# The completion count for context moves in the last attention unit

A Trainium2 kernel in raw Bass, reviewed for correctness before it was run.

## The reference

~~~python
import numpy as np
import jax
import jax.numpy as jnp
def _softmax(x, axis=-1):
    return jax.nn.softmax(x, axis=axis)
def _gelu(x):
    return jax.nn.gelu(x, approximate=True)
def _silu(x):
    return jax.nn.silu(x)
def _sigmoid(x):
    return jax.nn.sigmoid(x)
def _layernorm(x, axis=-1, eps=1e-05):
    m = jnp.mean(x, axis=axis, keepdims=True)
    v = jnp.var(x, axis=axis, keepdims=True)
    return (x - m) / jnp.sqrt(v + eps)
def _scatter_add(tgt, idx, src, axis=0):
    return tgt.at[idx].add(src)
def _segment_sum(src, seg, n):
    return jax.ops.segment_sum(src, seg, n)
kernel_name = 'mk_seq_preln_d1_jaxref_r8_5134b7'
def setup_inputs(seed: int=0):
    np.random.seed(seed)
    _w = jnp.asarray
    def _L0_attn_setup():
        import jax, jax.numpy as jnp
        from jax import lax
        import numpy as np
        B, T, C = (8, 256, 128)
        ATT_SCALE = 1.0
        LN_EPS = 1e-05
        def _layernorm(x, g, b):
            mu = jnp.mean(x, axis=-1, keepdims=True)
            var = jnp.mean(jnp.square(x - mu), axis=-1, keepdims=True)
            return (x - mu) * lax.rsqrt(var + LN_EPS) * g + b
        def _wkv_scan(k, v, td):
            kT = jnp.swapaxes(k, 0, 1)
            vT = jnp.swapaxes(v, 0, 1)
            def step(carry, kv):
                num, den = carry
                kt, vt = kv
                den = den * td + kt
                num = num * td + kt * vt
                return ((num, den), num / (den + 1e-08))
            z = jnp.zeros((k.shape[0], k.shape[2]), dtype=k.dtype)
            _, wkvT = lax.scan(step, (z, z), (kT, vT))
            return jnp.swapaxes(wkvT, 0, 1)
        def _reference_tuple_inner(x, time_decay, time_mix_k, time_mix_v, time_mix_r, Wk, Wv, Wr, Wo, ln_g, ln_b):
            x = _layernorm(x, ln_g, ln_b)
            last_x = jnp.pad(x[:, :-1], ((0, 0), (1, 0), (0, 0)))
            k = (x * time_mix_k + last_x * (1.0 - time_mix_k)) @ Wk.T
            v = (x * time_mix_v + last_x * (1.0 - time_mix_v)) @ Wv.T
            r = (x * time_mix_r + last_x * (1.0 - time_mix_r)) @ Wr.T
            k = k * ATT_SCALE
            td = jnp.exp(time_decay)
            wkv = _wkv_scan(jnp.exp(k), v, td)
            out = jax.nn.sigmoid(r) * wkv @ Wo.T
            new_state = x[:, -1:]
            return (out, new_state)
        key = jax.random.key(seed)
        ks = jax.random.split(key, 10)
        scale = 1.0 / np.sqrt(C)
        x = jax.random.normal(ks[0], (B, T, C), dtype=jnp.float32)
        Wk = jax.random.normal(ks[1], (C, C), dtype=jnp.float32) * scale
        Wv = jax.random.normal(ks[2], (C, C), dtype=jnp.float32) * scale
        Wr = jax.random.normal(ks[3], (C, C), dtype=jnp.float32) * scale
        Wo = jax.random.normal(ks[4], (C, C), dtype=jnp.float32) * scale
        decay_init = jnp.linspace(0.1, 0.45, C, dtype=jnp.float32)
        time_decay = jnp.log(decay_init / (1.0 - decay_init))
        time_mix_k = jax.random.uniform(ks[5], (1, 1, C), dtype=jnp.float32) * 0.375
        time_mix_v = jax.random.uniform(ks[6], (1, 1, C), dtype=jnp.float32) * 0.5
        time_mix_r = jax.random.uniform(ks[7], (1, 1, C), dtype=jnp.float32) * 0.375
        ln_g = jnp.ones((C,), dtype=jnp.float32)
        ln_b = jnp.zeros((C,), dtype=jnp.float32)
        return {'x': x, 'time_decay': time_decay, 'time_mix_k': time_mix_k, 'time_mix_v': time_mix_v, 'time_mix_r': time_mix_r, 'Wk': Wk, 'Wv': Wv, 'Wr': Wr, 'Wo': Wo, 'ln_g': ln_g, 'ln_b': ln_b}
    _L0_attn_in = _L0_attn_setup()
    def _L0_ffn_setup():
        import jax, jax.numpy as jnp
        import numpy as np
        NUM_NOD = 6
        MAX_PREV = 5
        NUM_EDGE = 20
        D = 128
        H = 8
        LN_EPS = 1e-06
        def _layernorm(x, g, b):
            mu = jnp.mean(x, axis=-1, keepdims=True)
            var = jnp.mean(jnp.square(x - mu), axis=-1, keepdims=True)
            return (x - mu) * jax.lax.rsqrt(var + LN_EPS) * g + b
        def _mha(q, k, v, wq, wk, wv, wo):
            B, S, d = q.shape
            dh = d // H
            qh = (q @ wq).reshape(B, S, H, dh)
            kh = (k @ wk).reshape(B, S, H, dh)
            vh = (v @ wv).reshape(B, S, H, dh)
            scores = jnp.einsum('bqhd,bkhd->bhqk', qh, kh) / jnp.sqrt(jnp.asarray(dh, q.dtype))
            attn = jax.nn.softmax(scores, axis=-1)
            ctx = jnp.einsum('bhqk,bkhd->bqhd', attn, vh).reshape(B, S, d)
            return ctx @ wo
        key = jax.random.key(seed)
        ks = jax.random.split(key, 12)
        B, S = (8, 128)
        scale = 1.0 / np.sqrt(D)
        return {'inputs': jax.random.normal(ks[0], (B, S, D), jnp.float32), 'ew': jax.random.uniform(ks[1], (NUM_NOD, 3), jnp.float32), 'act_w': jax.random.uniform(ks[2], (NUM_NOD,), jnp.float32), 'We': jax.random.normal(ks[3], (NUM_EDGE, D, D), jnp.float32) * scale, 'be': jnp.zeros((NUM_EDGE, D), jnp.float32), 'Wq': jax.random.normal(ks[4], (NUM_NOD, D, D), jnp.float32) * scale, 'Wk': jax.random.normal(ks[5], (NUM_NOD, D, D), jnp.float32) * scale, 'Wv': jax.random.normal(ks[6], (NUM_NOD, D, D), jnp.float32) * scale, 'Wo': jax.random.normal(ks[7], (NUM_NOD, D, D), jnp.float32) * scale, 'ln_g': jnp.ones((D,), jnp.float32), 'ln_b': jnp.zeros((D,), jnp.float32)}
    _L0_ffn_in = _L0_ffn_setup()
    _d = {'L0_attn_x': _L0_attn_in['x'], 'L0_attn_time_decay': _L0_attn_in['time_decay'], 'L0_attn_time_mix_k': _L0_attn_in['time_mix_k'], 'L0_attn_time_mix_v': _L0_attn_in['time_mix_v'], 'L0_attn_time_mix_r': _L0_attn_in['time_mix_r'], 'L0_attn_Wk': _L0_attn_in['Wk'], 'L0_attn_Wv': _L0_attn_in['Wv'], 'L0_attn_Wr': _L0_attn_in['Wr'], 'L0_attn_Wo': _L0_attn_in['Wo'], 'L0_attn_ln_g': _L0_attn_in['ln_g'], 'L0_attn_ln_b': _L0_attn_in['ln_b'], 'L0_ffn_ew': _L0_ffn_in['ew'], 'L0_ffn_act_w': _L0_ffn_in['act_w'], 'L0_ffn_We': _L0_ffn_in['We'], 'L0_ffn_be': _L0_ffn_in['be'], 'L0_ffn_Wq': _L0_ffn_in['Wq'], 'L0_ffn_Wk': _L0_ffn_in['Wk'], 'L0_ffn_Wv': _L0_ffn_in['Wv'], 'L0_ffn_Wo': _L0_ffn_in['Wo'], 'L0_ffn_ln_g': _L0_ffn_in['ln_g'], 'L0_ffn_ln_b': _L0_ffn_in['ln_b']}
    _x0 = _d['L0_attn_x']
    _d['L0_attn_x'] = jax.random.normal(jax.random.fold_in(jax.random.key(seed), 1), (4, 1024, 128), dtype=_x0.dtype)
    del _x0
    return _d
def reference(L0_attn_x, L0_attn_time_decay, L0_attn_time_mix_k, L0_attn_time_mix_v, L0_attn_time_mix_r, L0_attn_Wk, L0_attn_Wv, L0_attn_Wr, L0_attn_Wo, L0_attn_ln_g, L0_attn_ln_b, L0_ffn_ew, L0_ffn_act_w, L0_ffn_We, L0_ffn_be, L0_ffn_Wq, L0_ffn_Wk, L0_ffn_Wv, L0_ffn_Wo, L0_ffn_ln_g, L0_ffn_ln_b):
    def _L0_attn_ref(x, time_decay, time_mix_k, time_mix_v, time_mix_r, Wk, Wv, Wr, Wo, ln_g, ln_b):
        import jax, jax.numpy as jnp
        from jax import lax
        import numpy as np
        B, T, C = (8, 256, 128)
        ATT_SCALE = 1.0
        LN_EPS = 1e-05
        def _layernorm(x, g, b):
            mu = jnp.mean(x, axis=-1, keepdims=True)
            var = jnp.mean(jnp.square(x - mu), axis=-1, keepdims=True)
            return (x - mu) * lax.rsqrt(var + LN_EPS) * g + b
        def _wkv_scan(k, v, td):
            kT = jnp.swapaxes(k, 0, 1)
            vT = jnp.swapaxes(v, 0, 1)
            def step(carry, kv):
                num, den = carry
                kt, vt = kv
                den = den * td + kt
                num = num * td + kt * vt
                return ((num, den), num / (den + 1e-08))
            z = jnp.zeros((k.shape[0], k.shape[2]), dtype=k.dtype)
            _, wkvT = lax.scan(step, (z, z), (kT, vT))
            return jnp.swapaxes(wkvT, 0, 1)
        def _reference_tuple_inner(x, time_decay, time_mix_k, time_mix_v, time_mix_r, Wk, Wv, Wr, Wo, ln_g, ln_b):
            x = _layernorm(x, ln_g, ln_b)
            last_x = jnp.pad(x[:, :-1], ((0, 0), (1, 0), (0, 0)))
            k = (x * time_mix_k + last_x * (1.0 - time_mix_k)) @ Wk.T
            v = (x * time_mix_v + last_x * (1.0 - time_mix_v)) @ Wv.T
            r = (x * time_mix_r + last_x * (1.0 - time_mix_r)) @ Wr.T
            k = k * ATT_SCALE
            td = jnp.exp(time_decay)
            wkv = _wkv_scan(jnp.exp(k), v, td)
            out = jax.nn.sigmoid(r) * wkv @ Wo.T
            new_state = x[:, -1:]
            return (out, new_state)
        return _reference_tuple_inner(x, time_decay, time_mix_k, time_mix_v, time_mix_r, Wk, Wv, Wr, Wo, ln_g, ln_b)[0]
    def _L0_ffn_ref(inputs, ew, act_w, We, be, Wq, Wk, Wv, Wo, ln_g, ln_b):
        import jax, jax.numpy as jnp
        import numpy as np
        NUM_NOD = 6
        MAX_PREV = 5
        NUM_EDGE = 20
        D = 128
        H = 8
        LN_EPS = 1e-06
        def _layernorm(x, g, b):
            mu = jnp.mean(x, axis=-1, keepdims=True)
            var = jnp.mean(jnp.square(x - mu), axis=-1, keepdims=True)
            return (x - mu) * jax.lax.rsqrt(var + LN_EPS) * g + b
        def _mha(q, k, v, wq, wk, wv, wo):
            B, S, d = q.shape
            dh = d // H
            qh = (q @ wq).reshape(B, S, H, dh)
            kh = (k @ wk).reshape(B, S, H, dh)
            vh = (v @ wv).reshape(B, S, H, dh)
            scores = jnp.einsum('bqhd,bkhd->bhqk', qh, kh) / jnp.sqrt(jnp.asarray(dh, q.dtype))
            attn = jax.nn.softmax(scores, axis=-1)
            ctx = jnp.einsum('bhqk,bkhd->bqhd', attn, vh).reshape(B, S, d)
            return ctx @ wo
        nodes = {-1: inputs}
        lind = 0
        for c in range(NUM_NOD):
            nsrc = min(c + 1, MAX_PREV)
            snode = c - nsrc
            eq, ek, ev = (lind + nsrc - 1, lind, lind + nsrc // 2)
            in_q, in_k, in_v = (c - 1, snode, snode + nsrc // 2)
            q = ew[c, 0] * (nodes[in_q] @ We[eq] + be[eq])
            k = ew[c, 1] * (nodes[in_k] @ We[ek] + be[ek])
            v = ew[c, 2] * (nodes[in_v] @ We[ev] + be[ev])
            o = _mha(q, k, v, Wq[c], Wk[c], Wv[c], Wo[c])
            nodes[c] = act_w[c] * o + q
            lind += nsrc
        out = nodes[NUM_NOD - 1]
        return _layernorm(out, ln_g, ln_b)
    x = L0_attn_x
    x = x + _L0_attn_ref(_layernorm(x, axis=-1), L0_attn_time_decay, L0_attn_time_mix_k, L0_attn_time_mix_v, L0_attn_time_mix_r, L0_attn_Wk, L0_attn_Wv, L0_attn_Wr, L0_attn_Wo, L0_attn_ln_g, L0_attn_ln_b)
    x = x + _L0_ffn_ref(_layernorm(x, axis=-1), L0_ffn_ew, L0_ffn_act_w, L0_ffn_We, L0_ffn_be, L0_ffn_Wq, L0_ffn_Wk, L0_ffn_Wv, L0_ffn_Wo, L0_ffn_ln_g, L0_ffn_ln_b)
    return x
_drawn_inputs = setup_inputs
def setup_inputs(seed=0):
    import zlib
    import numpy as np
    out = dict(_drawn_inputs(seed))
    spreads = {'L0_attn_ln_g': (1.0, 0.2),
     'L0_attn_ln_b': (0.0, 0.1),
     'L0_ffn_be': (0.0, 0.1),
     'L0_ffn_ln_g': (1.0, 0.2),
     'L0_ffn_ln_b': (0.0, 0.1)}
    factors = {'L0_attn_time_mix_k': 2.954,
     'L0_attn_time_mix_r': 3.765,
     'L0_ffn_Wq': 64.0,
     'L0_ffn_Wk': 64.0}
    for name, (base, spread) in spreads.items():
        noise = np.random.default_rng([zlib.crc32(name.encode()), seed]).standard_normal(out[name].shape)
        drawn = base * np.exp(spread * noise) if base else spread * noise
        out[name] = jnp.asarray(drawn.astype(out[name].dtype))
    for name, factor in factors.items():
        out[name] = (out[name] * factor).astype(out[name].dtype)
    return out
~~~

## The kernel before

This version deadlocked:

~~~text
DeadlockException: Deadlock detected!
simulate(): machine quiescent with 19 timeline(s) still parked — deadlock:
  core 0 I-17808: parked on DeviceAcquire { device: Engine { engine: PE, component: WAIT_STAGE }, role: OTHER, parts: DeviceParts { mask: 65535, mode: 0 } }
  core 0 I-17808: parked on SemWait { wait: SyncWait { sync_type: semaphore, id: 131, ant_name: Some("a_exp"), wait_mode: sem_ge_imm, wait_value: Some(3045), wait_reg: None }, receive_overhead_ns: 29 }
  core 0 I-17810: parked on DeviceAcquire { device: Engine { engine: PE, component: WAIT_STAGE }, role: OTHER, parts: DeviceParts { mask: 65535, mode: 0 } }
  core 0 I-26596: parked on SemWait { wait: SyncWait { sync_type: semaphore, id: 211, ant_name: Some("d_ctx0"), wait_mode: sem_ge_imm, wait_value: Some(3808), wait_reg: None }, receive_overhead_ns: 4 }
  core 0 I-34570: parked on SemWait { wait: SyncWait { sync_type: semaphore, id: 211, ant_name: Some("d_ctx0"), wait_mode: sem_ge_imm, wait_value: Some(3936), wait_reg: None }, receive_overhead_ns: 7 }
  core 0 I-34572: parked on DeviceAcquire { device: Engine { engine: DVE, component: WAIT_STAGE }, role: OTHER, parts: DeviceParts { mask: 65535, mode: 0 } }
  core 0 I-34574: parked on DeviceAcquire { device: Engine { engine: DVE, component: WAIT_STAGE }, role: OTHER, parts: DeviceParts { mask: 65535, mode: 0 } }
  core 0 I-34575: parked on DeviceAcquire { device: Engine { engine: DVE, component: WAIT_STAGE }, role: OTHER, parts: DeviceParts { mask: 65535, mode: 0 } }
[cut]
~~~

Parts that the change does not touch are left out, as marked.

~~~python
from contextlib import ExitStack
import concourse.bass as bass
from concourse import mybir
F32 = mybir.dt.float32
BF16 = mybir.dt.bfloat16
ALU = mybir.AluOpType
ACT = mybir.ActivationFunctionType
AX_X = mybir.AxisListType.X
P = 128
BANK = 512
NODES = 6
MAX_PREV = 5
H = 8
VW = 32
HG = P // VW
LOOKAHEAD = 14
E_SLOTS = 10
Q_SLOTS = (0, 1, 2, 0, 1, 0)
K_SLOTS = (0, 1, 0, 1, 0, 2)
LN_EPS = 1e-5
LN_EPS_OUT = 1e-6
WKV_EPS = 1e-8
# ... lines 23 to 34 left out
def build(nc, x, time_decay, mix_k, mix_v, mix_r, Wk, Wv, Wr, Wo, ln_g, ln_b, ew, act_w, We, be,
          fWq, fWk, fWv, fWo, fln_g, fln_b, out):
    B, S, D = x.shape
    DH = D // H
    NCH = S // P
    NHALF = S // BANK
    CPB = BANK // P
    NR = HG * CPB
    UNITS = NODES * B
    GPU = (H // HG) * NHALF
    UC = GPU * NCH
    GROUPS = UNITS * GPU
    STEPS = UNITS * UC
    SPLIT = DH * len(Q_SLOTS)
    AUG = SPLIT + 3
    EXP_SCALE = DH ** -0.5
    SPILLED = NODES - 3
    LAST = UNITS - 1
    LAST_STEP = STEPS + 2 * NCH
    ctx = ExitStack()
    with ctx:
        def sb(name, shape, dt=F32):
            return ctx.enter_context(nc.sbuf_tensor(name, shape, dt))
        def dram(name, shape, dt=F32):
            return nc.dram_tensor(name, shape, dt, kind="Internal").ap()
        def sem(name):
            return ctx.enter_context(nc.semaphore(name))
# ... lines 62 to 107 left out
        bank = [ctx.enter_context(nc.psum_tensor(f"bank{i}", [P, BANK], F32)) for i in range(8)]
        ST_BANKS, MAX_BANKS, CTX_BANK, MISC = (0, 1, 2), (3, 4, 5), 6, 7
# ... lines 110 to 129 left out
        C_TD, C_MIX, C_OMM, C_LNG, C_LNB = 0, 1, 4, 7, 8
        C_EW, C_ACTW, C_BQ, C_BK = 9, 27, 33, 39
# ... lines 132 to 134 left out
        WE_KV, W_KV, W_TIME = 0, 2 * NODES, 4 * NODES
        we_t = k_aug_f[:, 0, :].rearrange("p (n d) -> p n d", d=D)
        NE = We.shape[0]
# ... lines 138 to 140 left out
        DMA = 16
        TIME_LOADS = 4 + 1 + 3 + 2
        WEIGHT_LOADS = 2 + 1 + 3 * NODES + 4 + 2
        AUG_LOADS_K = len(ascending_runs(K_SLOTS))
        AUG_LOADS_Q = len(ascending_runs(Q_SLOTS))
        AUG_ALL = DMA * (AUG_LOADS_K + AUG_LOADS_Q)
# ... lines 147 to 157 left out
        EARLY = 4
# ... lines 159 to 167 left out
        MIX_STAGES = 18
        EARLY_AT = ((0, 0), (1, 2), (2, 6), (3, 8))
        WEIGHTS_AT, UNIT0_AT = 8, 2 + MIX_STAGES
        FOLDS_AT = UNIT0_AT + 3 - NODES
        TURNS = 8 + MIX_STAGES + 1
        LATE_AT = ((4, -13), (5, 6), (6, 25), (7, 44))
# ... lines 174 to 180 left out
        def tensor_program(e):
# ... lines 182 to 379 left out
            for s in range(-LOOKAHEAD, LAST_STEP):
                for j in range(HG):
                    n = HG * s + j
                    if 0 <= s < STEPS:
                        G, chunk = divmod(s, NCH)
                        u, g = divmod(G, GPU)
                        hg, qh = divmod(g, NHALF)
                        h = hg * HG + j
# ... lines 388 to 399 left out
                    if m < GROUPS * NCH * HG:
                        G, t = divmod(m, NCH * HG)
                        u, g = divmod(G, GPU)
                        hg, qh = divmod(g, NHALF)
                        row, kh = divmod(t, NHALF)
# ... lines 405 to 416 left out
                        ring += 1
                    if j % 2:
                        stages(s, j // 2)
                        G = (s + LOOKAHEAD - 1) // NCH
                        if j == 3 and s % NCH == 2 and 0 <= G < GROUPS:
                            i = MAX_BANKS[ring % 3]
                            e.wait_ge(v_mx, ring - 2)
                            e.wait_ge(v_cmb, G + 1)
                            e.transpose(bank[i][0:NR, 0:P], max_col[:, G % 2, :], ident[:, :]).then_inc(p_mx, 1)
                            ring += 1
                z = s - 1
                if 0 <= z < STEPS:
                    G, chunk = divmod(z, NCH)
                    u, g = divmod(G, GPU)
                    hg = g // NHALF
                    e.wait_ge(a_exp, HG * z + HG)
                    if chunk == 0:
                        if g == 0:
                            e.wait_ge(v_v, 2 * u + 2)
                            if u < 2:
                                e.wait_ge(g_vones, u + 1)
                        if G > 0:
                            e.wait_ge(a_cv, G)
                    for j in range(HG):
                        done = e.matmul(bank[CTX_BANK][j * VW:(j + 1) * VW, :], v_aug[:, u % 2, chunk, hg * HG + j, :],
                                        e_ring[:, (HG * z + j) % E_SLOTS, :], start=(chunk == 0), stop=(chunk == NCH - 1))
                    done.then_inc(p_ctx, 1)
        def scalar_program(e):
            def mix(i, k):
                y, ek, ekv, er, num = mixing_sets[i]
                xT = mixing_xTs[i]
                if k == TURN:
                    e.wait_ge(p_mt, i + 1)
                    e.wait_ge(v_pad, i + 1)
                    e.activation(xT[:, 1:BANK + 1], bank[where["turn", i]][:, :], ACT.Identity,
                                 bias=col[:, C_LNB:C_LNB + 1], scale=col[:, C_LNG:C_LNG + 1]).then_inc(a_xT, 1)
                if k == PROJ_K:
                    e.wait_ge(p_mk, i + 1)
                    e.activation(ek, bank[where["k", i]][:, :], ACT.Exp).then_inc(a_ek, 1)
                if k == PROJ_R:
                    e.wait_ge(p_mr, i + 1)
                    e.activation(er, bank[where["r", i]][:, :], ACT.Exp, scale=-1.0).then_inc(a_er, 1)
                if k == DEN and i < EARLY:
                    e.wait_ge(a_er, i + 1)
                    e.activation(er, er, ACT.Copy, bias=1.0).then_inc(a_r1, 1)
                if k == TURN2:
                    e.wait_ge(p_mt2, i + 1)
                    e.activation(node_ring[:, i // 2, 0, half_of(i % 2)], bank[where["turn2", i]][:, :],
                                 ACT.Copy).then_inc(a_node, 1)
            def replicate_bias(c):
                ev = node_sources(c)[0][2]
                if c == 0:
                    e.wait_ge(a_be, 1)
                e.activation(we_t[:, 12 + c, :], be_cols[:, ev:ev + 1].to_broadcast([P, P]), ACT.Copy).then_inc(a_rep, 1)
            def fold(c):
                eq = node_sources(c)[0][0]
                ewq, ewk, ewv = (col[:, C_EW + 3 * c + i:C_EW + 3 * c + i + 1] for i in range(3))
                bk = bank[where["fold", c]]
                if c == 0:
                    e.wait_ge(d_weights, DMA * WEIGHT_LOADS)
                e.activation(w_edge_q[:, c, :], w_edge_q[:, c, :], ACT.Copy, scale=ewq)
                e.activation(w_o[:, c, :], w_o[:, c, :], ACT.Copy, scale=col[:, C_ACTW + c:C_ACTW + c + 1])
                e.activation(col[:, C_BQ + c:C_BQ + c + 1], be_cols[:, eq:eq + 1], ACT.Copy, scale=ewq)
                e.wait_ge(p_fold, c + 1)
                e.activation(w_k_fold[:, c, :], bk[:, 0:P], ACT.Copy, scale=ewk)
                e.activation(w_v_fold[:, c, :], bk[:, P:2 * P], ACT.Copy, scale=ewv)
                e.activation(v_bias[:, c, :], bk[:, 2 * P:3 * P], ACT.Copy, scale=ewv)
                e.activation(col[:, C_BK + c:C_BK + c + 1], bk[:, 3 * P:3 * P + 1], ACT.Copy, scale=ewk).then_inc(a_fold, 1)
            def evict_q(u, hf):
                c, b = divmod(u, B)
                e.wait_ge(p_q, 2 * u + hf + 1)
                if c == 0:
                    e.wait_ge(d_x2_out[b], DMA * NHALF)
                    e.wait_ge(a_fold, 1)
                elif c < NODES - 1:
                    e.wait_ge(d_spill[b], DMA * c)
                e.activation(node_ring[:, b, (c + 1) % 2, half_of(hf)], bank[where["q", u, hf]][:, :], ACT.Identity,
                             bias=col[:, C_BQ + c:C_BQ + c + 1]).then_inc(a_q, 1)
            def evict_head_k(u, hf):
                c, _ = divmod(u, B)
                e.wait_ge(p_kh, 2 * u + hf + 1)
                if u > 0:
                    e.wait_ge(d_part_k, DMA * u)
                else:
                    e.wait_ge(a_fold, 1)
                e.activation(k_part[:, 0, half_of(hf)], bank[where["kh", u, hf]][:, :], ACT.Identity,
                             bias=col[:, C_BK + c:C_BK + c + 1]).then_inc(a_k1, 1)
            def evict_head_q(u, hf):
                e.wait_ge(p_qh, 2 * u + hf + 1)
                if u > 0:
                    e.wait_ge(d_part_q, DMA * u)
                e.activation(q_part[:, 0, half_of(hf)], bank[where["qh", u, hf]][:, :], ACT.Copy).then_inc(a_q1, 1)
            def second_k(u, hf):
                e.wait_ge(v_kr, 2 * u + hf + 1)
                e.activation(k_part[:, 1, half_of(hf)], rest[:, half_of(hf)], ACT.Copy).then_inc(a_k2, 1)
            def second_q(u, hf):
                e.wait_ge(v_qr, 2 * u + hf + 1)
                e.activation(q_part[:, 1, half_of(hf)], rest[:, half_of(hf)], ACT.Copy).then_inc(a_q2, 1)
            def final_turn(u, hf):
                b = u % B
                e.wait_ge(p_ft, 2 * b + hf + 1)
                if b > 0:
                    e.wait_ge(d_out, DMA * b)
                e.activation(last_y[:, half_of(hf)], bank[MISC][:, :], ACT.Copy).then_inc(a_ft, 1)
            def last_turn(hf):
                e.wait_ge(p_last, 2 * hf + 2)
                if hf == 0:
                    e.wait_ge(d_out, DMA * (B - 1))
                e.activation(last_y[:, half_of(hf)], bank[MISC][:, :], ACT.Copy).then_inc(a_last, 1)
            def stages(s, half):
                u, r = divmod(s, UC)
                nxt, prev = u + 1, u - 1
                if 1 <= nxt < UNITS:
                    k = r - shift_of(nxt)
                    if half == 0:
                        if k in (0, 1):
                            evict_q(nxt, k)
                        if k in (2, 3):
                            evict_head_k(nxt, k - 2)
                        if k in (5, 6):
                            evict_head_q(nxt, k - 5)
                    if k == 4:
                        second_k(nxt, half)
                    if k == 7:
                        second_q(nxt, half)
                if 0 <= prev < LAST and half == 0 and prev // B == NODES - 1 and r in (15, 16):
                    final_turn(prev, r - 15)
                if (s, half) == (STEPS, 0):
                    last_turn(0)
                if (s, half) == (STEPS + 6, 0):
                    last_turn(1)
                if half == 1:
                    for i, k in late_stages(s):
                        mix(i, k)
            e.wait_ge(d_time, DMA * TIME_LOADS)
            e.activation(col[:, C_TD:C_TD + 1], col[:, C_TD:C_TD + 1], ACT.Exp).then_inc(a_td, 1)
            e.wait_ge(p_wt, 1)
            e.wait_ge(v_omm, 1)
            bk = bank[where["time"]]
            for n in range(3):
                for k, cc in enumerate((C_MIX, C_OMM)):
                    e.activation(w_time_t[:, 2 * n + k, :], bk[:, n * P:(n + 1) * P], ACT.Copy,
                                 scale=col[:, cc + n:cc + n + 1]).then_inc(a_wt, 1)
            e.activation(w_time_t[:, 6, :], bk[:, 3 * P:4 * P], ACT.Copy).then_inc(a_wt, 1)
            for t in range(TURNS):
                for i, k in early_stages(t):
                    mix(i, k)
                w = t - WEIGHTS_AT
                if 0 <= w < 3:
                    e.wait_ge(p_we, w + 1)
                    e.activation(we_t[:, 4 * w:4 * w + 4, :].rearrange("p n d -> p (n d)"), bank[where["edge", w]][:, :],
                                 ACT.Copy).then_inc(a_we, 1)
                if w == 3:
                    e.wait_ge(p_be, 1)
                    e.activation(be_cols, bank[where["be"]][:, 0:NE], ACT.Copy).then_inc(a_be, 1)
                if w == 4:
                    for c in range(NODES):
                        replicate_bias(c)
                if w == 5:
                    fold(0)
                if 1 <= t - FOLDS_AT + 1 < NODES:
                    fold(t - FOLDS_AT + 1)
                z = t - UNIT0_AT
                if z == 0:
                    for hf in range(NHALF):
                        evict_head_k(0, hf)
                    for hf in range(NHALF):
                        evict_q(0, hf)
                if z == 2:
                    for hf in range(NHALF):
                        evict_head_q(0, hf)
                    for hf in range(NHALF):
                        second_k(0, hf)
                if z == 4:
                    for hf in range(NHALF):
                        second_q(0, hf)
            for s in range(-LOOKAHEAD, LAST_STEP):
                for j in range(HG):
                    n = HG * s + j
                    if 0 <= s < STEPS:
                        i = ST_BANKS[n % 3]
                        if n == 0:
                            e.wait_ge(p_mt2, EARLY)
                        if n >= E_SLOTS and (n - E_SLOTS) % HG in (0, 2):
                            e.wait_ge(p_ctx, (n - E_SLOTS) // HG + 1)
                        e.wait_ge(p_st, n + 1)
                        e.activation(e_ring[:, n % E_SLOTS, :], bank[i][:, :], ACT.Exp, scale=EXP_SCALE).then_inc(a_exp, 1)
                    if j % 2:
                        stages(s, j // 2)
                if s > 0 and s % NCH == 0 and s // NCH <= GROUPS:
                    G = s // NCH - 1
                    if G >= 2:
                        e.wait_ge(d_ctx[G % 2], ctx_moves(G - 2))
                    e.wait_ge(p_ctx, NCH * (G + 1))
                    e.activation(raw[:, G % 2, :], bank[CTX_BANK][:, :], ACT.Copy).then_inc(a_cv, 1)
        def ctx_moves(G):
            per = HG + 1
            n = per * (G // 2 + 1)
            if G // GPU == LAST:
                n -= (G % GPU) // 2 + 1
                n += HG * ((G % GPU) // 2 + 1)
            return DMA * n
        def vector_program(e):
            own = [0]
            def step(done):
                own[0] += 1
                done.then_inc(v_own, 1)
            def after():
                e.wait_ge(v_own, own[0])
            def statistics(src_, area):
                s3 = src_.rearrange("p (k c) -> p k c", c=D)
                for k in range(CPB):
                    done = e.bn_stats(stats[:, area, k, :], s3[:, k, :])
                step(done)
            def inverse(area, of_variance, signal):
                after()
                for k in range(CPB):
                    done = e.bn_aggr(meanvar[:, area, k, :], stats[:, area, k, :])
                step(done)
                after()
                e.tensor_scalar(vareps[:, area, :], meanvar[:, area, :, 1], *of_variance, ALU.mult, ALU.add).then_inc(signal, 1)
            def apply(dst, src_, area):
                s3, d3 = (t.rearrange("p (k c) -> p k c", c=D) for t in (src_, dst))
                for k in range(CPB):
                    done = e.tensor_scalar(d3[:, k, :], s3[:, k, :], meanvar[:, area, k, 0:1], rstd[:, area, k:k + 1],
                                           ALU.subtract, ALU.mult)
                return done
            def mix(i, k):
                b, hf = divmod(i, 2)
                y, ek, ekv, er, num = mixing_sets[i]
                xT, xs = mixing_xTs[i], xs_of(i)
                keep = [carried_col[:, b, n:n + 1] for n in range(2)]
                if k == STAT:
                    e.wait_ge(d_x[b], DMA)
                    statistics(xs, i)
                if k == INVERSE:
                    inverse(i, (1.0 + LN_EPS, LN_EPS * LN_EPS), v_var)
                if k == APPLY:
                    e.wait_ge(g_rs1, i + 1)
                    if i >= EARLY:
                        e.wait_ge(p_mt2, i)
                    apply(y, xs, i).then_inc(v_y, 1)
                if k == TURN:
                    if hf == 0:
                        if i >= EARLY:
                            e.wait_ge(p_mr, i)
                        e.memset(xT[:, 0:1], 0.0).then_inc(v_pad, 1)
                    else:
                        e.wait_ge(a_xT, i)
                        if i >= EARLY:
                            e.wait_ge(p_mr, i)
                        e.tensor_copy(xT[:, 0:1], mixing_xTs[i - 1][:, BANK:BANK + 1]).then_inc(v_pad, 1)
                if k == PROJ_V:
                    e.wait_ge(p_mv, i + 1)
                    e.wait_ge(a_ek, i + 1)
                    e.tensor_tensor(ekv, bank[where["v", i]][:, :], ek, ALU.mult).then_inc(v_ekv, 1)
                if k == DEN:
                    if hf == 1:
                        after()
                    e.wait_ge(p_mt, i + 1)
                    e.tensor_tensor_scan(y, td, ek, 0.0 if hf == 0 else keep[0], ALU.mult, ALU.add).then_inc(v_den, 1)
                    if hf == 0:
                        e.wait_ge(v_den, i + 1)
                        step(e.tensor_copy(keep[0], y[:, BANK - 1:BANK]))
                if k == NUM:
                    e.wait_ge(v_ekv, i + 1)
                    done = e.tensor_tensor_scan(num, td, ekv, 0.0 if hf == 0 else keep[1], ALU.mult, ALU.add)
                    step(done)
                    if hf == 0:
                        after()
                        step(e.tensor_copy(keep[1], num[:, BANK - 1:BANK]))
                if k == PRODUCT:
                    if i < EARLY:
                        e.wait_ge(a_r1, i + 1)
                    else:
                        e.wait_ge(g_r1, i - EARLY + 1)
                    e.wait_ge(v_den, i + 1)
                    e.scalar_tensor_tensor(out=er, in0=y, scalar=WKV_EPS, in1=er, op0=ALU.add, op1=ALU.mult).then_inc(v_prod, 1)
                if k in (INV_A, INV_B):
                    e.wait_ge(v_prod, i + 1)
                    for n in ((0, 1), (2, 3))[k - INV_A]:
                        done = e.reciprocal(ek[:, n * P:(n + 1) * P], er[:, n * P:(n + 1) * P])
                    done.then_inc(v_inv, 1)
                if k == GATE and i < EARLY:
                    e.wait_ge(v_inv, 2 * i + 2)
                    after()
                    e.tensor_tensor(ekv, num, ek, ALU.mult).then_inc(v_gate, 1)
                if k == OUT:
                    e.wait_ge(p_mo, i + 1)
                    e.tensor_tensor(xs, bank[where["out", i]][:, :], xs, ALU.add).then_inc(v_x2, 1)
                if k == STAT2:
                    e.wait_ge(v_x2, i + 1)
                    statistics(xs, i)
                if k == INVERSE2:
                    inverse(i, (1.0, LN_EPS), v_var2)
                if k == APPLY2:
                    e.wait_ge(g_rs2, i + 1)
                    if i >= EARLY:
                        e.wait_ge(g_gate, i - EARLY + 1)
                    apply(num, xs, i).then_inc(v_n2, 1)
            def order_heads():
                e.wait_ge(d_weights, DMA * WEIGHT_LOADS)
                for dst, raw_ in ((w_k_fold, raw_w[:, W_KV:W_KV + NODES, :]), (w_q, raw_wq)):
                    e.tensor_copy(dst[:, :, :].rearrange("p n (d h) -> p n d h", h=H),
                                  raw_.rearrange("p n (h d) -> p n d h", h=H)).then_inc(v_order, 1)
            def rest_k(u, hf):
                c, _ = divmod(u, B)
                e.wait_ge(a_k1, 2 * u + hf + 1)
                if u > 0:
                    e.wait_ge(g_q3, 2 * u)
                e.scalar_tensor_tensor(out=rest[:, half_of(hf)], in0=bank[where["kh", u, hf]][:, :],
                                       scalar=col[:, C_BK + c:C_BK + c + 1], in1=k_part[:, 0, half_of(hf)],
                                       op0=ALU.add, op1=ALU.subtract).then_inc(v_kr, 1)
            def rest_q(u, hf):
                e.wait_ge(a_q1, 2 * u + hf + 1)
                e.wait_ge(g_k3, 2 * u + 2)
                e.tensor_tensor(rest[:, half_of(hf)], bank[where["qh", u, hf]][:, :], q_part[:, 0, half_of(hf)],
                                ALU.subtract).then_inc(v_qr, 1)
            def evict_v(u, hf):
                c, _ = divmod(u, B)
                k0 = hf * CPB
                bias = v_bias[:, c, :].rearrange("p (o h d) -> p o h d", o=1, h=H).to_broadcast([P, CPB, H, DH])
                if u >= 2:
                    e.wait_ge(p_ctx, UC * (u - 1))
                if u == 1 and hf == 0:
                    e.wait_ge(p_mt2, EARLY)
                if u == 0:
                    e.wait_ge(a_fold, NODES)
                e.wait_ge(p_v, 2 * u + hf + 1)
                e.tensor_tensor(v_aug[:, u % 2, k0:k0 + CPB, :, 0:DH],
                                bank[where["v", u, hf]][:, :].rearrange("p (k h d) -> p k h d", k=CPB, h=H),
                                bias, ALU.add).then_inc(v_v, 1)
            def add_out(u, hf):
                c, b = divmod(u, B)
                node = node_ring[:, b, (c + 1) % 2, half_of(hf)]
                e.wait_ge(p_o, 2 * u + hf + 1)
                e.tensor_tensor(node, bank[MISC][:, :], node, ALU.add).then_inc(v_oa, 1)
            def final_norm(u, k):
                b = u % B
                yh = [last_y[:, half_of(hf)] for hf in range(NHALF)]
                hf = k // 3
                n = 2 * b + hf + 1
                if k % 3 == 0:
                    e.wait_ge(a_ft, n)
                    statistics(yh[hf], 2 * B)
                if k % 3 == 1:
                    inverse(2 * B, (1.0, LN_EPS_OUT), v_fvar)
                if k % 3 == 2:
                    e.wait_ge(g_rsf, n)
                    apply(yh[hf], yh[hf], 2 * B).then_inc(v_fn, 1)
            def last_invert(hf, k):
                den = last_den[:, hf * BANK + k * P:hf * BANK + (k + 1) * P]
                if k == 0:
                    e.wait_ge(d_last_den, DMA * H * (hf + 1))
                step(e.reciprocal(den, den))
            def last_normalise(hf):
                after()
                e.wait_ge(d_ctx[hf], ctx_moves(LAST * GPU + 2 + hf))
                e.tensor_tensor(ctxT[:, half_of(hf)], ctxT[:, half_of(hf)], last_den[:, half_of(hf)], ALU.mult).then_inc(v_ctx, 1)
            def last_add(hf):
                node = node_ring[:, B - 1, NODES % 2, half_of(hf)]
                e.wait_ge(p_last, 2 * hf + 1)
                e.tensor_tensor(node, bank[MISC][:, :], node, ALU.add).then_inc(v_lo, 1)
            def last_norm(hf, k):
                y = last_y[:, half_of(hf)]
                if k == 0:
                    e.wait_ge(a_last, hf + 1)
                    statistics(y, 2 * B)
                if k == 1:
                    inverse(2 * B, (1.0, LN_EPS_OUT), v_lvar)
                if k == 2:
                    e.wait_ge(g_rsl, hf + 1)
                    step(apply(y, y, 2 * B))
            def last_affine(hf):
                y, x2 = last_y[:, half_of(hf)], last_x2[:, half_of(hf)]
                y3 = y.rearrange("p (k c) -> p k c", c=D)
                g3, b3 = (t[:, :].rearrange("p (o c) -> p o c", o=1).to_broadcast([P, CPB, D]) for t in (out_g, out_b))
                after()
                step(e.tensor_tensor(y3, y3, g3, ALU.mult))
                after()
                step(e.tensor_tensor(y3, y3, b3, ALU.add))
                after()
                e.wait_ge(d_x2_last[hf], DMA)
                e.tensor_tensor(y, y, x2, ALU.add).then_inc(v_z, 1)
            def stages(s, half):
                u, r = divmod(s, UC)
                nxt, prev = u + 1, u - 1
                if 1 <= nxt < UNITS:
                    k = r - shift_of(nxt)
                    if half == 1 and k in (2, 3):
                        rest_k(nxt, k - 2)
                    if half == 1 and k in (5, 6):
                        rest_q(nxt, k - 5)
                    if half == 0 and r in (26, 27):
                        evict_v(nxt, r - 26)
                if 0 <= prev < LAST:
                    if half == 0 and r == 5:
                        e.wait_ge(d_den_in, DMA * (prev + 1))
                        if prev > 0:
                            e.wait_ge(d_rden_out, DMA * prev)
                        e.reciprocal(rden_pack[:, :], den_pack[:, :]).then_inc(v_rec, 1)
# ... lines 818 to 863 left out
            for s in range(-LOOKAHEAD, LAST_STEP):
                for j in range(HG):
# ... lines 866 to 875 left out
                    if j % 2:
                        stages(s, j // 2)
                        G = (s + LOOKAHEAD - 1) // NCH
# ... lines 879 to 885 left out
                G = (s + LOOKAHEAD) // NCH
# ... lines 887 to 891 left out
        def gpsimd_program(e):
# ... lines 893 to 963 left out
            def stages(s, half):
# ... lines 965 to 972 left out
                G = (s + LOOKAHEAD - 2) // NCH
# ... lines 974 to 1022 left out
        def sync_program(e):
# ... lines 1024 to 1073 left out
            def move_max(G):
                u, g = divmod(G, GPU)
                hg, qh = divmod(g, NHALF)
                r = G % 2
# ... lines 1078 to 1084 left out
            def move_ctx(G):
                u, g = divmod(G, GPU)
                hg, qh = divmod(g, NHALF)
                r = G % 2
# ... lines 1089 to 1101 left out
            def load_den(u):
                for r in range(2):
                    e.wait_ge(d_ctx[r], ctx_moves(u * GPU + 2 + r))
                e.dma_start(den_pack[:, :], den_dram[u % 2].rearrange("h (a s) -> (h a) s", s=H * S // P)).then_inc(d_den_in, DMA)
            def spread_rden(u):
# ... lines 1107 to 1139 left out
            def stages(s, half):
                u, r = divmod(s, UC)
                nxt, prev = u + 1, u - 1
                if half == 0:
# ... lines 1144 to 1156 left out
                    G = (s + LOOKAHEAD - 3) // NCH
                    if s % NCH == 4 and 0 <= G < GROUPS:
                        move_max(G)
                    G = (s - 9) // NCH
                    if s % NCH == 1 and 0 <= G < GROUPS and G % GPU:
                        move_ctx(G)
                    G = (s - 15) // NCH
                    if s % NCH == 7 and 0 <= G < GROUPS and G % GPU == 0:
                        move_ctx(G)
                    if 0 <= prev < LAST:
# ... lines 1167 to 1248 left out
_INS = ["L0_attn_x", "L0_attn_time_decay", "L0_attn_time_mix_k", "L0_attn_time_mix_v", "L0_attn_time_mix_r",
# ... lines 1250 to 1252 left out
def kernel(**inputs):
# ... lines 1254 to 1259 left out
    for name in _INS:
        a = _np.ascontiguousarray(inputs[name])
        arrays[f"in_{name}"] = a
        args.append(nc.dram_tensor(f"in_{name}", a.shape, _mybir.dt.from_np(a.dtype), kind="ExternalInput").ap())
    out = nc.dram_tensor("out_0", arrays["in_L0_attn_x"].shape, F32, kind="ExternalOutput").ap()
# ... lines 1265 to 1268 left out
~~~

## The change

`ctx_moves(G)` states how far `d_ctx[G % 2]` must have climbed once the context rows of group `G` have left `raw`. An ordinary group makes `HG + 1` moves: four head blocks and one row set of softmax denominators. In the last unit the denominators go straight to `last_den` and are counted on `d_last_den`, so only the four head blocks should remain on `d_ctx`. The change drops the extra `HG` moves per group from the last unit's total, so that its waits can be met.

~~~diff
--- before.py
+++ after.py
@@ -613,9 +613,8 @@
             per = HG + 1
             n = per * (G // 2 + 1)
             if G // GPU == LAST:
                 n -= (G % GPU) // 2 + 1
-                n += HG * ((G % GPU) // 2 + 1)
             return DMA * n
         def vector_program(e):
             own = [0]
             def step(done):
~~~

## The check

The check is the build for the chip, then a run in the instruction-level simulator with its race detector on. The run must end, and the outputs must be finite and agree with the reference within bounds. The ways it can end:

A. it passes
B. a data race: two accesses to the same memory (SBUF, PSUM or DRAM) that nothing orders, a PSUM bank conflict among them
C. a semaphore race: a wait that different increments can meet, or an increment or clear that is not ordered with a wait and can change what the wait sees
D. deadlock or hang: instructions wait on each other for ever, whether the build finds the cycle, the simulator stops, or the run times out
E. NaN or inf turns up in an output or on the way
F. wrong values: finite, but they differ from the reference by more than the check allows
G. a read of memory that was never written or still holds another tile's data, or an access out of bounds
H. the build refuses the kernel: no space, an operand or instruction that the hardware rules do not allow, or a check of the builder such as low-precision accumulation
I. the chip stops the program with an error

## The review, before the run

**Sizes.** B=4, S=1024, H=8, HG=4, NHALF=2, NCH=8. So GPU=4, UC=32, UNITS=24, GROUPS=96, STEPS=768. The last unit is G=92..95. With `hg, qh = divmod(g, NHALF)`, G=92 and 94 belong to half 0, and 93 and 95 to half 1.

**The old deadlock.** The old counts are ctx_moves(92) = 16·(235−1+4) = 3808 and ctx_moves(94) = 16·(240−2+8) = 3936. Both appear in the report.
- ACT is parked on 3808 at s=760, before it copies G=94 into `raw[:, 0]`.
- PE's wait on a_exp for 3045 agrees: exps through step 760 give 3044.
- `d_ctx[0]` never gets the extra four increments per group.

**New counts.** ctx_moves(92) = 16·234 = 3744 and ctx_moves(94) = 16·238 = 3808. For the odd parity, 93 and 95 give the same values. This is exact if each last-unit group puts four moves on `d_ctx`. `move_ctx` is not shown, but the retained subtraction and `d_last_den` fit that. Earlier units keep 5 per group and are unaffected. This deadlock should go.

**What the old report says about `d_last_den`.** The wait for 3936 has an id directly below instructions parked at the DVE wait stage. In the visible code only `last_normalise(0)` on DVE asks for ctx_moves(94).
- DVE is in order, so `last_invert(0, 0..3)` had already run and `e.wait_ge(d_last_den, DMA * H * (hf + 1))` had passed at 128.
- At that moment ACT had not copied G=94, so no denominator of heads 4–7 in half 0 existed in `raw`. DMA cannot read PSUM, as the Trainium skill's PSUM page states. PE's next overwrite of `CTX_BANK` is gated only by `a_cv`, so ACT's copy is the only way out of the bank.
- The eight completions must therefore be four from G=92 and four from G=93. G=93 is the other half.

**Consequence for `last_den`.** For half 0 the needed groups are 92 and 94, but the wait is met by 92 and 93.
- `e.reciprocal(den, den)` covers all 128 partitions of the half, in place. The G=94 DMA then writes the head 4–7 rows of the same columns.
- Nothing orders the two. DVE has no max work left after about s=754, while `move_ctx(94)` is issued at s=761. The reciprocal can easily come first, leaving a raw denominator for the multiply.
- `last_normalise` waits on `d_ctx` only after the reciprocal, which is too late. The old run never reached the G=94 write, so it could not show this conflict.

**Reuse of `raw`.** ACT's only release for `raw[:, G % 2, :]` is `e.wait_ge(d_ctx[G % 2], ctx_moves(G - 2))`. For G=94 it now covers the four head moves of G=92. Denominator moves out of the same slot, counted on `d_last_den`, are not covered. The DMA page of the skill says completion is not FIFO per issuing engine, so sharing a queue does not close this. G=95 has the same gap against G=93. This is a second unordered pair, and it may be met first, at s=760.

**Semaphore view.** Moves of 92, 93 and 94 all raise `d_last_den`, and nothing waits for those of 93 before those of 94 are issued, so the 128 threshold can be met by different sets. A semaphore-race report is the nearest alternative.

**Checked and found safe.**
- `load_den` uses units below LAST, so its counts are unchanged.
- CTX_BANK: PE waits on `a_cv` at chunk 0, and ACT waits for `NCH * (G + 1)` on `p_ctx`.
- e_ring reuse waits on `p_ctx`; the ST banks are not touched by the change.
- Shapes, dtypes, allocations and numerics are untouched. The old version built and ran to s=760.

**Least trusted place:** the `d_last_den` wait in `last_invert`, with the `raw` release in ACT next.

A 8%, B 58%, C 20%, D 4%, E 2%, F 4%, G 3%, H 0.5%, I 0.5%.

Forecast: B.

## The result

The version failed with a data race.

~~~text
RaceCondition: Single-core race (core 0)
WRITE(mixing) without proper synchronization with prior op WRITE(mixing) which is DVE instruction #3859, but this WRITE is only synchronized with DVE instructions through #3858. The current op is SDMA packets on HWDGE queue of SP (qSPDynamicHW) engines 0,1,2,3,4,5,6,7,8,9,10,11,12,13,14,15 (#1225 on engine 0).
Prior Instruction I-34564 : DVE Reciprocal wait:S[d_last_den]>=128 out=[dt.float32@mixing_set+2048:[[3072, 128], [1, 128]]] in=[dt.float32@mixing_set+2048:[[3072, 128], [1, 128]]]  update:S[v_own]++1
Current Instruction I-38037 :  SP DMACopy wait:S[a_cv]>=95 out=[dt.float32@mixing_set+198656:[[3072, 16], [1, 512]]] in=[dt.float32@raw_set+16384:[[1024, 16], [1, 512]]] queue=qSPDynamicHW mode=Copy oob_is_err=True cce_op=AluOpType.bypass single_packet=False ant_dge_precooked=False  update:S[d_last_den]+=16
~~~

## The repair

A later version passed the same check. Against the failing version:

~~~diff
--- before.py
+++ after.py
@@ -601,18 +601,20 @@
                             e.wait_ge(p_ctx, (n - E_SLOTS) // HG + 1)
                         e.wait_ge(p_st, n + 1)
                         e.activation(e_ring[:, n % E_SLOTS, :], bank[i][:, :], ACT.Exp, scale=EXP_SCALE).then_inc(a_exp, 1)
                     if j % 2:
                         stages(s, j // 2)
                 if s > 0 and s % NCH == 0 and s // NCH <= GROUPS:
                     G = s // NCH - 1
                     if G >= 2:
                         e.wait_ge(d_ctx[G % 2], ctx_moves(G - 2))
+                    if G - 2 >= LAST * GPU:
+                        e.wait_ge(d_last_den, DMA * HG * (G - LAST * GPU))
                     e.wait_ge(p_ctx, NCH * (G + 1))
                     e.activation(raw[:, G % 2, :], bank[CTX_BANK][:, :], ACT.Copy).then_inc(a_cv, 1)
         def ctx_moves(G):
             per = HG + 1
             n = per * (G // 2 + 1)
             if G // GPU == LAST:
                 n -= (G % GPU) // 2 + 1
             return DMA * n
         def vector_program(e):
@@ -760,19 +762,19 @@
                     statistics(yh[hf], 2 * B)
                 if k % 3 == 1:
                     inverse(2 * B, (1.0, LN_EPS_OUT), v_fvar)
                 if k % 3 == 2:
                     e.wait_ge(g_rsf, n)
                     apply(yh[hf], yh[hf], 2 * B).then_inc(v_fn, 1)
             def last_invert(hf, k):
                 den = last_den[:, hf * BANK + k * P:hf * BANK + (k + 1) * P]
                 if k == 0:
-                    e.wait_ge(d_last_den, DMA * H * (hf + 1))
+                    e.wait_ge(d_last_den, DMA * HG * (3 + hf))
                 step(e.reciprocal(den, den))
             def last_normalise(hf):
                 after()
                 e.wait_ge(d_ctx[hf], ctx_moves(LAST * GPU + 2 + hf))
                 e.tensor_tensor(ctxT[:, half_of(hf)], ctxT[:, half_of(hf)], last_den[:, half_of(hf)], ALU.mult).then_inc(v_ctx, 1)
             def last_add(hf):
                 node = node_ring[:, B - 1, NODES % 2, half_of(hf)]
                 e.wait_ge(p_last, 2 * hf + 1)
                 e.tensor_tensor(node, bank[MISC][:, :], node, ALU.add).then_inc(v_lo, 1)
~~~

## Which parts matter

Each of these was run through the same check:

- only the part of the repair at lines 610 to 610 (from `e.wait_ge(p_ctx, NCH * (G + 1))`) of the failing version: failed with a data race, as before
- only the part of the repair at lines 769 to 769 (from `e.wait_ge(d_last_den, DMA * H * (hf + 1))`) of the failing version: passed the check

## Why

The deleted line was wrong, and deleting it was right: the repair leaves `ctx_moves` as the change left it. With the first deadlock gone, the run reached the write that exposes a second counting error, which the deadlock had hidden, in `last_invert`:

`e.wait_ge(d_last_den, DMA * H * (hf + 1))`

**What the threshold means.** For hf = 0 it is 16·8·1 = 128, the value in the message. It is meant to say that all eight heads' denominators for half 0 are in `last_den`. The last unit is G = 92 to 95, each group carrying `HG` = 4 heads. By `hg, qh = divmod(g, NHALF)`, half 0 belongs to groups 92 and 94, and half 1 to 93 and 95. Groups finish in the order 92, 93, 94, 95, so the first eight denominator moves come from 92 and 93. That gives 2·4·16 = 128 while heads 4 to 7 of half 0 are still missing. For hf = 1 the value is 256, all sixteen moves, which is right.

**The two instructions.**
- The prior one waits on 128, so it is `last_invert(0, 0)`. It writes 128 partitions by 128 columns from element 2048 of a 3072-element row.
- The current one waits on `a_cv` for 95, so it moves group 94. Its destination offset 198656 is 64·3072 + 2048, that is partitions 64 to 79 from the same column. With DH = 16 that is head 4.
- Its source offset 16384 is 16·1024, partition 16 of `raw`, slot 0, which is the slot of group 94.

The reciprocal's 128 columns lie inside the DMA's 512, on 16 shared partitions. The DMA waits for ACT's copy and for nothing that this reciprocal signals. The reciprocal's wait does not include this DMA. Hence the unordered pair of writes, with DVE ordered only through #3858 and the reciprocal at #3859.

**Which repair lines matter.** The new threshold `DMA * HG * (3 + hf)` gives 192 for hf = 0: groups 92, 93 and 94. For hf = 1 it still gives 256. That line alone passed the check. The lines added before ACT's copy, run alone, failed with a data race as before. The threshold is therefore the repair of the reported fault, and it restores the dependency that the arithmetic needs: the reciprocal follows the data it inverts.

**What the other lines add.** At G = 94 ACT also waits for 16·4·2 = 128, and at G = 95 for 192. Group 95's moves need `a_cv` at 96, so with this wait they cannot start before 192 is reached. The 192 in `last_invert(0)` can then be met only by groups 92 to 94. The lines also put the reuse of `raw` behind the denominator moves of the two groups before. The check did not demand them.

**Not settled.** Why the detector accepts the reuse of `raw`, and increments of groups 94 and 95 on one semaphore, without the ACT lines is not shown. The issue order inside `move_ctx` may supply it.

## On a chip

Yes: the code leaves the group 94 DMA and the in-place reciprocal unordered, and the Trainium skill's page "DMA: Bandwidth & Descriptors" leaves the completion semaphore as the ordering a kernel can rely on. If the reciprocal runs first and the DMA lands before the multiply, heads 4 to 7 of half 0 in the last unit are multiplied by the raw denominator instead of its reciprocal, so the output is wrong without an error. No chip run is shown.

## The review in hindsight

The review was right, and it named the pair that the tool reported: the in-place reciprocal under the 128 wait against the group 94 denominator DMA. Two steps decided it. The layout `divmod(g, NHALF)` showed that the first eight moves are groups 92 and 93. The old deadlock report showed that DVE had already passed that wait before ACT copied group 94.

One flaw is real. On the reuse of `raw` the review wrote "so sharing a queue does not close this", called it "a second unordered pair" and said it might be met first. The threshold alone passed with the race detector on, so the check sees no such race.

The skill's statement that completion is not FIFO is illustrated by a later DMA on fewer engines than an earlier one. Its semaphore write lands only after earlier writes from the same engine, so a later move over the same 16 engines can cover an earlier one. The review did not make that distinction. It depends on the order inside `move_ctx`, which is in lines left out, so the pair should have been marked as open.

## What to carry to other kernels

When a semaphore threshold is meant to say that certain pieces have arrived, list the increments in the order in which they are issued and check which pieces make up the count. Here eight moves came from both halves, and the wait needed twelve. When a change removes a deadlock, review the waits and writes behind the place where the old run stopped, because that run never exercised them, and also the waits it had already passed that were meant to cover those writes, as the 128 here. A wait for which later, unrelated increments can also count is exact only if something holds those increments back until the threshold is reached.
